# A change to a kernel

A Trainium2 kernel in raw Bass. Each change is traced through the code before it is run; then its result is given, and at the end why.

## The inputs

From the reference program:

~~~python
kernel_name = 'mk_adj_resnorm_d2_adj_r2_afcbfd'
_drawn_inputs = setup_inputs
def setup_inputs(seed: int=0):
    np.random.seed(seed)
    _w = jnp.asarray
    def _rec_inputs():
        import jax
        import jax.numpy as jnp
        _gk = jax.random.key(seed)
        x = -0.0002928 + 1 * jax.random.normal(jax.random.fold_in(_gk, 1), (8, 1024, 128), jnp.float32)
        _a = jax.random.bernoulli(jax.random.fold_in(_gk, 2), 0.0078125, (8, 1024, 1024))
        _a = jnp.logical_or(_a, jnp.swapaxes(_a, -1, -2))
        _a = jnp.logical_or(_a, jnp.eye(1024, dtype=bool))
        adj = _a.astype(jnp.int32)
        return (x, adj)
    x, adj = _rec_inputs()
    def _L0_gnn_setup():
        import jax, jax.numpy as jnp
        import numpy as np
        UNITS = 128
        NUM_HEADS = 8
        HEAD_DIM = UNITS // NUM_HEADS
        B, N = (8, 1024)
        key = jax.random.key(seed)
        ks = jax.random.split(key, 7)
        node_features = jax.random.normal(ks[0], (B, N, UNITS), dtype=jnp.float32)
        adjacency_matrix = jax.random.randint(ks[1], (B, N, N), 0, 2, dtype=jnp.int32)
        s = 1.0 / np.sqrt(UNITS)
        Wq = jax.random.normal(ks[2], (UNITS, UNITS), dtype=jnp.float32) * s
        Wk = jax.random.normal(ks[3], (UNITS, UNITS), dtype=jnp.float32) * s
        Wv = jax.random.normal(ks[4], (UNITS, UNITS), dtype=jnp.float32) * s
        Wo = jax.random.normal(ks[5], (UNITS, UNITS), dtype=jnp.float32) * s
        bo = jnp.zeros((UNITS,), dtype=jnp.float32)
        return {'node_features': node_features, 'adjacency_matrix': adjacency_matrix, 'Wq': Wq, 'Wk': Wk, 'Wv': Wv, 'Wo': Wo, 'bo': bo}
    _L0_gnn_all = _L0_gnn_setup()
    _L0_gnn_in = {k: v for k, v in _L0_gnn_all.items() if k in ('Wq', 'Wk', 'Wv', 'Wo', 'bo')}
    del _L0_gnn_all
    def _L1_gnn_setup():
        import jax, jax.numpy as jnp
        import numpy as np
        B, S, DIN, DOUT = (8, 1024, 128, 128)
        ALPHA = 0.2
        NEG = -9000000000000000.0
        key = jax.random.key(seed)
        k1, k2, k3, k4 = jax.random.split(key, 4)
        x = jax.random.normal(k1, (B, S, DIN), dtype=jnp.float32)
        adj = jax.random.randint(k2, (B, S, S), 0, 2, dtype=jnp.int32)
        limW = float(np.sqrt(6.0 / (DIN + DOUT)))
        lima = float(np.sqrt(6.0 / (2 * DOUT + 1)))
        W = jax.random.uniform(k3, (DOUT, DIN), jnp.float32, -limW, limW)
        a = jax.random.uniform(k4, (1, 2 * DOUT), jnp.float32, -lima, lima)
        return {'x': x, 'adj': adj, 'W': W, 'a': a}
    _L1_gnn_all = _L1_gnn_setup()
    _L1_gnn_in = {k: v for k, v in _L1_gnn_all.items() if k in ('W', 'a')}
    del _L1_gnn_all
    return {'x': x, 'adj': adj, 'L0_gnn_Wq': _L0_gnn_in['Wq'], 'L0_gnn_Wk': _L0_gnn_in['Wk'], 'L0_gnn_Wv': _L0_gnn_in['Wv'], 'L0_gnn_Wo': _L0_gnn_in['Wo'], 'L0_gnn_bo': _L0_gnn_in['bo'], 'L1_gnn_W': _L1_gnn_in['W'], 'L1_gnn_a': _L1_gnn_in['a']}
def setup_inputs(seed=0):
    import zlib
    import numpy as np
    out = dict(_drawn_inputs(seed))
    spreads = {'L0_gnn_bo': (0.0, 0.1)}
    factors = {}
    for name, (base, spread) in spreads.items():
        noise = np.random.default_rng([zlib.crc32(name.encode()), seed]).standard_normal(out[name].shape)
        drawn = base * np.exp(spread * noise) if base else spread * noise
        out[name] = jnp.asarray(drawn.astype(out[name].dtype))
    for name, factor in factors.items():
        out[name] = (out[name] * factor).astype(out[name].dtype)
    return out
~~~

## The kernel

This version passes the check below. Parts that the changes do not touch are left out, as marked.

~~~python
from contextlib import ExitStack
import concourse.bass as bass
from concourse import mybir
ALU = mybir.AluOpType
ACT = mybir.ActivationFunctionType
F32 = mybir.dt.float32
BF16 = mybir.dt.bfloat16
F16 = mybir.dt.float16
I32 = mybir.dt.int32
AX_X = mybir.AxisListType.X
EPS = 1e-5
ALPHA = 0.2
BIG = 2.0 ** 30
FLOOR = -1.0e8
NEG_STEP = 4
KPART = (0, 0, 1, 1, 0, 2)
QPART = (0, 1, 0, 1, 2, 0)
BLOCKS = len(KPART)
UNITS = 64
PAIRED = 12
MASKED_BY = ("ssss" "sssm" "ssss" "ssss"
             "ssmm" "msms" "ssmm" "mssm"
             "sssm" "smsm" "sssm" "ssmm"
             "mssm" "ssdm" "mssm" "sssm")
SP_AT = {
    2: [("xT", 1)], 16: [("raw5", 0)], 17: [("raw6", 0)], 19: [("raw7", 0)],
    23: [("raw0", 1)], 26: [("partsq", 1)],
    30: [("partsk", 1), ("shift", 1)], 31: [("raw1", 1)], 35: [("stackq", 1)], 37: [("stackk", 1)],
    38: [("stackr", 1)], 40: [("store0", -2)], 42: [("x", 0), ("raw2", 1)], 51: [("raw3", 1)], 52: [("raw4", 1)],
    55: [("store1", -2)],
}
PE_AT = {
    0: [("out0", -2)], 3: [("out7", -2)], 6: [("out4", -2)], 7: [("ctx0", -1)], 9: [("out6", -2)], 10: [("out3", -2)],
    11: [("ctx1", -1)], 14: [("out1", -2), ("ctxT", -1)], 15: [("out2", -2)], 17: [("wo", -1), ("out5", -2)],
    19: [("q", 1)], 22: [("k", 1)], 27: [("x1T", -1)], 30: [("cc", 1)], 32: [("h0", -1)], 35: [("fi", -1)],
    39: [("h1", -1)], 62: [("v0", 1)], 63: [("v1", 1)],
}
ACT_AT = {
    2: [("mask1", 0), ("acc2", -1)], 4: [("acc3", -1)], 8: [("mask2", 0)], 12: [("mask3", 0)], 14: [("ctxT", -1)],
    15: [("mask4", 0)], 17: [("mask5", 0)], 19: [("q", 1), ("mask6", 0)], 22: [("k", 1)], 24: [("mask7", 0)],
    26: [("x1T", -1)], 30: [("cc", 1)], 32: [("h0", -1)], 34: [("acc0", 0)], 35: [("fi", -1)], 36: [("acc1", 0)], 39: [("h1", -1)],
    62: [("v0", 1)], 63: [("v1", 1), ("mask0", 1)],
}
POOL_AT = {
    6: [("pow1", -1)], 17: [("pow3", -2)], 22: [("pow2", -2), ("hsum", -1)], 51: [("residual", 0)],
}
DVE_AT = {
    1: [("out7", -2)], 5: [("out4", -2)], 7: [("ctx0", -1)], 9: [("out6", -2), ("out3", -2)], 10: [("ctx1", -1)],
    12: [("out1", -2)], 14: [("out2", -2)], 16: [("wo", -1), ("out5", -2), ("stats1", -1)], 17: [("aggr1", -1)],
    18: [("stats3", -2), ("q0", 1)], 21: [("k0", 1), ("norm1", -1)], 25: [("aggr3", -2)],
    26: [("stats2", -2)], 27: [("cc", 1)], 32: [("xsum", 1)], 34: [("aggr2", -2), ("keep0", -1), ("keep1", -1)],
    35: [("atts0", -1)], 38: [("atts1", -1)], 42: [("atts2", -1)], 45: [("atts3", -1)],
    46: [("atts4", -1)], 54: [("atts5", -1)], 56: [("atts6", -1), ("norm2", -2)], 58: [("atts7", -1)],
    59: [("norm3", -2)], 62: [("out0", -1)],
}
CONTEXT_AFTER = 6
QPARTS = (0, 0, 1)
KPARTS = (0, 1, 0)
GROWN = 2.0 ** 11
SHIFT_GROWN = 2.0 ** 7
OFFSET_BITS = -70
EXPONENT = 40.0
FARTHEST = 60.0
def jobs_at(table, b, pos, batches):
    return [(name, b + off) for name, off in table.get(pos, []) if 0 <= b + off < batches]
def context_at(b, pos, batches):
    me, n = (b, pos - CONTEXT_AFTER) if pos >= CONTEXT_AFTER else (b - 1, pos + UNITS - CONTEXT_AFTER)
    return (me, n // 2) if n % 2 == 0 and 0 <= me < batches else None
def unit_at(u):
    c, n = divmod(u, UNITS // 2)
    t, p = divmod(n, 4)
    return c, t, p
def ring_plan(batches):
    uses = []
    for b in range(-1, batches + 2):
        for pos in range(UNITS):
            if 0 <= b < batches:
                uses.append(("unit", b, pos))
            uses += [(name, me, 0) for name, me in jobs_at(PE_AT, b, pos, batches)
                     if not (me == batches - 1 and name[:3] == "out")]
    slot = {use: i % 3 for i, use in enumerate(uses)}
    holder = {use: uses[i - 3] if i >= 3 else None for i, use in enumerate(uses)}
    return slot, holder, uses[-3:]
def masked_count(b, u):
    return b * (UNITS - MASKED_BY.count("m")) + u + 1 - MASKED_BY[:u + 1].count("m")
def build_fast(nc, sems, needed, x, xT, adjT, Wq, Wk, Wv, Wo, bo, W, a, out):
    B, N, D = x.shape
    H = 8
    HD = D // H
    T = N // 128
    HALF = N // 2
    HG = 4
    NG = H // HG
    CONTEXTS = UNITS // 2
    QW = N // 4
    SCALE = 1.0 / float(HD) ** 0.5
    PAIRS = H // 2
    KROWS = len(KPARTS) * HD
    SROWS = KROWS + 1
    HW = D + 2
    VW = 32
    NORM_WEIGHT = 0.5078125
    TINY = 2.0 ** OFFSET_BITS
    X1_NORM = 1.001 * float(D) ** 0.5
    HIGHEST = X1_NORM * ((1.0 - ALPHA) ** 2 + 1.0) ** 0.5
    WIDEST = X1_NORM * ((1.0 - ALPHA) ** 2 + (1.0 + ALPHA) ** 2) ** 0.5
    STACK_DMAS = 6
    SUMS = 2 * VW + 1
    RAW = 2
    LAST_LAG = 3
    slot, holder, last_uses = ring_plan(B)
    with ExitStack() as ctx:
        def sb(name, shape, dt):
            return ctx.enter_context(nc.sbuf_tensor(name, shape, dt))
        def sem(name):
            return sems.enter_context(nc.semaphore(name))
        slots = [ctx.enter_context(nc.psum_tensor(f"slot{i}", [128, N], F32)) for i in range(3)]
        acc = ctx.enter_context(nc.psum_tensor("acc", [128, N], F32))
        ident = sb("ident", [128, 128], F32)
        ones = sb("ones", [128, 128], F32)
        same = sb("same", [128, 128], BF16)
# ... lines 122 to 143 left out
        masks = [sb(f"mask{i}", [128, T, N], BF16) for i in range(2)]
        qst = [sb(f"qst{i}", [128, PAIRS, N], F16) for i in range(2)]
        kst = [sb(f"kst{i}", [128, PAIRS, N], F16) for i in range(2)]
        vst = [sb(f"vst{i}", [128, T, H, HD + 1], F32) for i in range(2)]
# ... lines 148 to 176 left out
        w_of = turn1[:, D:2 * D]
        dencol = turn1[:, 2 * D:3 * D].rearrange("p (h w) -> p h w", h=HG)
        ctxT = [sb(f"ctxT{g}", [128, N], F32)[:] for g in range(NG)]
        ctxn = turn1[:].rearrange("p (t d) -> p t d", t=T)
        x1T = turn1[:]
        ctxnT = turn2
        fi_all = turn2
        partmem = atts[:, 2:4].rearrange("p q t n -> p (q t n)")
        parts = [[partmem.bitcast(F16)[:, (2 * s + i) * N:(2 * s + i + 1) * N] for i in range(2)] for s in range(2)]
        squares = [partmem.bitcast(BF16)[:, (4 + s) * N:(5 + s) * N] for s in range(2)]
        q_scratch = nc.dram_tensor("q_scratch", [H, 3, HD, N], F16, kind="Internal").ap()
        k_scratch = nc.dram_tensor("k_scratch", [H, 3, HD, N], F16, kind="Internal").ap()
        flag_scratch = nc.dram_tensor("flag_scratch", [1, 128], I32, kind="Internal").ap()
        shift_scratch = nc.dram_tensor("shift_scratch", [H, N], F16, kind="Internal").ap()
        PSUM_JOBS = ["q", "k", "cc", "v0", "v1", "ctx0", "ctx1", "ctxT", "wo", "x1T", "h0", "h1", "fi",
                     *[f"out{k}" for k in range(T)]]
        full = {j: sem(f"{j}_full") for j in ["unit", *PSUM_JOBS]}
        taken = {j: sem(f"{j}_taken") for j in PSUM_JOBS}
        exp_done = sem("exp_done")
        masked = sem("masked")
        contexts_done = sem("contexts_done")
        acc_read = [sem(f"acc{g}_read") for g in range(NG)]
        wqk_in = sem("wqk_in")
        consts_in = sem("consts_in")
        bo_in = sem("bo_in")
        consts_made = sem("consts_made")
        setup_mm = sem("setup_mm")
        setup_copied = sem("setup_copied")
        usq_made = sem("usq_made")
        unorm_mm = sem("unorm_mm")
        unorm_made = sem("unorm_made")
        uroot_made = sem("uroot_made")
        bound_made = sem("bound_made")
        xT_in = sem("xT_in")
        x_in = sem("x_in")
        xb_made = sem("xb_made")
        raw_in = [sem(f"raw{i}_in") for i in range(RAW)]
        masks_made = sem("masks_made")
        part0_made = sem("part0_made")
        parts_out = [sem("q_parts_out"), sem("k_parts_out")]
        kmax_made = sem("kmax_made")
        worst_made = sem("worst_made")
        shift_out = sem("shift_out")
# ... lines 220 to 233 left out
        pool_step = sem("pool_step")
        def slot_of(name, me, u=0):
            return slots[slot[name, me, u]]
        def free_for(name, me, u=0):
            was = holder[name, me, u]
            if was is None:
                return exp_done, 0
            return released(*was)
        def released(job, b, n):
            if job != "unit":
                return taken[job], b + 1
            if MASKED_BY[n] == "d":
                return masked, masked_count(b, n)
            return exp_done, b * UNITS + n + 1
        def attention_of(me, k):
            if me == B - 1:
                return [*slots, acc][k // 2][:, k % 2 * HALF:k % 2 * HALF + D + 1]
            return slot_of(f"out{k}", me)[:, 0:D + 1]
        def weights_of(b, u):
            return weights[:, (b * UNITS + u) % PAIRED]
        def reused(b, u):
            return (b * UNITS + u - PAIRED) // 2 + 1
        block = ctx.enter_context(nc.Block())
        bo_row = bo.rearrange("(o d) -> o d", o=1)
        @block.sync
        def _(sp):
            def load_xT(b):
                if b > 0:
                    for name in ("q", "k", "v0", "v1"):
                        sp.wait_ge(full[name], b)
                    sp.wait_ge(xsum_made, b)
                sp.dma_start(xT_sb[:], xT[b]).then_inc(xT_in, 16)
            def load_x(b):
                if b > 0:
                    sp.wait_ge(x1_made, b)
                sp.dma_start(x_sb[:], x[b].rearrange("(t p) d -> p t d", p=128)).then_inc(x_in, 16)
            def load_raw(b, t):
                if b * T + t >= RAW:
                    sp.wait_ge(masks_made, b * T + t - RAW + 1)
                sp.dma_start(raw[t % RAW][:], adjT[b, t * 128:(t + 1) * 128, :]).then_inc(raw_in[t % RAW], 16)
            def send_parts(b, s):
                if b > 0:
                    sp.wait_ge(stack_in[(b - 1) % 2], ((b - 1) // 2 + 1) * 16 * STACK_DMAS)
                sp.wait_ge(taken["qk"[s]], b + 1)
                for r, i in enumerate(QPARTS if s == 0 else KPARTS):
                    sp.dma_start((q_scratch if s == 0 else k_scratch)[:, r], parts[s][i]).then_inc(parts_out[s], 16)
            def send_shift(b):
                if b > 0:
                    sp.wait_ge(stack_in[(b - 1) % 2], ((b - 1) // 2 + 1) * 16 * STACK_DMAS)
                sp.wait_ge(taken["cc"], b + 1)
                sp.dma_start(shift_scratch, negshift[:]).then_inc(shift_out, 16)
            def load_stack(b, what):
                i = b % 2
                if b > 1:
                    sp.wait_ge(full["unit"], (b - 1) * UNITS)
                if what == "q":
                    sp.wait_ge(parts_out[0], (b + 1) * 48)
# ... lines 291 to 296 left out
                for j in range(2):
# ... lines 298 to 301 left out
                    else:
                        scratch = (q_scratch if what == "q" else k_scratch).rearrange("(p j) i d n -> j (i d) p n", j=2)
                        to = (qst if what == "q" else kst)[i]
                        sp.dma_start(to[at:at + KROWS], scratch[j]).then_inc(stack_in[i], 16)
            def store(b, k):
                sp.wait_ge(y_made[k], b + 1)
                tt = slice(4 * k, 4 * k + 4)
                sp.dma_start(out[b].rearrange("(t p) d -> p t d", p=128)[:, tt], x1[b % 2][:, tt]).then_inc(out_done[b % 2], 16)
# ... lines 310 to 324 left out
            def send_flags():
                sp.wait_ge(too_far_made, 1)
                sp.dma_start(flag_scratch.rearrange("o h -> h o"), too_far[:]).then_inc(flags_out, 16)
                sp.wait_ge(flags_out, 16)
                sp.dma_start(too_far_row[:], flag_scratch).then_inc(flags_in, 16)
# ... lines 330 to 340 left out
                    for name, me in jobs_at(SP_AT, b, pos, B):
                        if not (b == -1 and name in ("xT", "raw0", "raw1")):
                            job(name, me)
                    if b == B - 1 and pos == UNITS - 1:
                        send_flags()
            for i in range(2):
                sp.wait_ge(out_done[i], 32 * len(range(i, B, 2)))
        @block.tensor
        def _(pe):
            kw = dict(start=True, stop=True)
            def unit(b, u):
                c, t, p = unit_at(u)
                ps = slot_of("unit", b, u)
                cols = slice(c * HALF, (c + 1) * HALF)
                if b == 0 and u == 0:
                    pe.wait_ge(consts_made, 2)
                if u == 0:
                    pe.wait_ge(stack_in[b % 2], (b // 2 + 1) * 16 * STACK_DMAS)
                pe.wait_ge(*free_for("unit", b, u))
                by_pe = MASKED_BY[u] == "m"
                for j in range(2):
                    rows = slice(64 * j, 64 * j + SROWS)
                    mm = pe.matmul(ps[:, j * HALF:(j + 1) * HALF], kst[b % 2][rows, p, t * 128:(t + 1) * 128],
                                   qst[b % 2][rows, p, cols], start=True, stop=not by_pe)
                if by_pe:
                    pe.wait_ge(masks_made, b * T + t + 1)
                    for j in range(2):
                        to = slice(j * HALF, (j + 1) * HALF)
                        if u % 2 == 0:
                            for i in range(4):
                                rows = slice(VW * i, VW * (i + 1))
                                mm = pe.matmul(ps[rows, to], same[:, rows], masks[b % 2][:, t, cols], start=False, stop=True)
                        else:
                            mm = pe.matmul(ps[:, to], same[:], masks[b % 2][:, t, cols], start=False, stop=True)
                mm.then_inc(full["unit"], 1)
            def context(b, n):
                c, t, p = unit_at(2 * n)
                g = p // 2
                by = MASKED_BY[2 * n:2 * n + 2]
                if "m" in by:
                    pe.wait_ge(exp_done, b * UNITS + 2 * n + by.rindex("m") + 1)
                if by != "mm":
                    pe.wait_ge(masked, masked_count(b, 2 * n + 1))
                if t == 0:
                    pe.wait_ge(acc_read[g], 2 * b + c)
                    pe.wait_ge(taken["v0"], b + 1)
                    pe.wait_ge(taken["v1"], b + 1)
                    if b == 0 and c == 0 and g == 0:
                        pe.wait_ge(unorm_made, 1)
                bank = slice(g * HALF, (g + 1) * HALF)
                for i in range(HG):
                    mm = pe.matmul(acc[VW * i:VW * i + HD + 1, bank], vst[b % 2][:, t, g * HG + i],
                                   weights_of(b, 2 * n + i // 2)[:, i % 2 * HALF:i % 2 * HALF + HALF],
                                   start=(t == 0), stop=(t == T - 1))
                mm.then_inc(contexts_done, 1)
            def att_of(j, k):
                return atts[:, k // 2, j, k % 2 * 128:k % 2 * 128 + 128]
            begun = []
            def last_outs(me):
                for g in range(NG):
                    pe.wait_ge(acc_read[g], 2 * B)
                for use in last_uses:
                    pe.wait_ge(*released(*use))
                def add_keys(j, first):
                    pe.wait_ge(atts_made, me * T + j + 1)
                    for k in range(first, first + 4):
                        pe.matmul(attention_of(me, k), att_of(j, k), hst[:, j, 1:D + 2], start=(j == 0), stop=False)
                    if j == T - 1:
                        pe.wait_ge(hsum_split, me + 1)
                        for k in range(first, first + 4):
                            pe.matmul(attention_of(me, k), pick[:], hparts[:], start=False,
                                      stop=True).then_inc(full[f"out{k}"], 1)
                for j in range(T + LAST_LAG):
                    if j < T:
                        add_keys(j, 0)
                    if j >= LAST_LAG:
                        add_keys(j - LAST_LAG, 4)
            def job(name, me):
                if name[:3] == "out":
# ... lines 420 to 429 left out
                    for j in range(T):
                        pe.matmul(to, att_of(j, k), hst[:, j, 1:D + 2], start=(j == 0), stop=False)
                    pe.matmul(to, pick[:], hparts[:], start=False, stop=True).then_inc(full[name], 1)
                    return
                ps = slot_of(name, me)
# ... lines 435 to 462 left out
                elif name in ("ctx0", "ctx1"):
                    for g in range(NG):
                        pe.wait_ge(acc_read[g], 2 * me + int(name[3]) + 1)
                    for t in range(4):
                        for g in range(NG):
# ... lines 468 to 470 left out
                elif name == "ctxT":
                    for t in range(T):
                        if t % 4 == 0:
                            pe.wait_ge(taken[f"ctx{t // 4}"], me + 1)
                        mm = pe.transpose(ps[:, t * 128:(t + 1) * 128], ctxn[:, t], ident[:])
                elif name == "wo":
                    pe.wait_ge(taken["ctxT"], me + 1)
                    for t in range(T):
                        mm = pe.matmul(ps[:, t * 128:(t + 1) * 128], ctxnT[:, t * 128:(t + 1) * 128], wo[:], **kw)
# ... lines 480 to 485 left out
                elif name in ("h0", "h1"):
                    if me == B - 1 and name == "h0":
                        keep_busy(ps, 5)
                    pe.wait_ge(taken["x1T"], me + 1)
                    for t in range(4):
                        u = 4 * int(name[1]) + t
# ... lines 492 to 496 left out
                elif name == "fi":
                    pe.wait_ge(taken["x1T"], me + 1)
                    for c in range(2):
                        cols = slice(c * HALF, (c + 1) * HALF)
                        mm = pe.matmul(ps[:, cols], uwide[:], x1T[:, cols], **kw)
                mm.then_inc(full[name], 1)
            def fold_second_layer():
                pe.wait_ge(consts_in, 64)
                pe.wait_ge(consts_made, 2)
                for c in range(2):
                    pe.matmul(acc[:, c * HALF:(c + 1) * HALF], ident[:], turn2[:, c * HALF:(c + 1) * HALF], **kw)
                pe.transpose(acc[:, 0:D], w_of, ident[:])
                pe.matmul(acc[:, D:D + 2], w_of, acol[:], **kw)
                pe.matmul(acc[:, 256:256 + D], w_of, awide, **kw)
                mm = pe.matmul(acc[:, 386:387], dencol.rearrange("p h w -> p (h w)"), ones[:, 0:1], **kw)
                mm.then_inc(setup_mm, 1)
            def keep_busy(to, times):
                for _ in range(times):
                    pe.matmul(to[:, 0:HALF], same[:], masks[(B - 2) % 2][:, 0, 0:HALF], **kw)
# ... lines 516 to 518 left out
            for b in range(-1, B + 2):
                for pos in range(UNITS):
# ... lines 521 to 528 left out
                    if b == -1 and pos == UNITS - 1:
                        pe.wait_ge(usq_made, 1)
                        pe.matmul(acc[:, 384:386], ones[:], usq[:], **kw).then_inc(unorm_mm, 1)
        @block.scalar
        def _(act):
            def exp_unit(b, u):
                ps = slot_of("unit", b, u)
                act.wait_ge(full["unit"], b * UNITS + u + 1)
                if MASKED_BY[u] == "d":
                    to = ps[:]
                else:
                    if b * UNITS + u >= PAIRED:
                        act.wait_ge(contexts_done, reused(b, u))
                    to = weights_of(b, u)
                act.activation(to, ps[:], ACT.Exp, scale=SCALE / GROWN ** 2).then_inc(exp_done, 1)
            def make_mask(b, t):
                if b > 1:
                    act.wait_ge(atts_made, (b - 1) * T)
                m = t % RAW
                act.wait_ge(raw_in[m], (b * (T // RAW) + t // RAW + 1) * 16)
                act.activation(masks[b % 2][:, t], raw[m][:], ACT.Relu, bias=cutoff[:], scale=-BIG).then_inc(masks_made, 1)
            def read_acc(b, k):
                c, g = divmod(k, 2)
                act.wait_ge(contexts_done, b * CONTEXTS + (c + 1) * CONTEXTS // 2 - 1 + g)
                act.wait_ge(taken["v1"], b + 1)
                act.wait_ge(full[f"ctx{c}"], b)
                act.activation(ctxT[g][:, c * HALF:(c + 1) * HALF], acc[:, g * HALF:(g + 1) * HALF],
                               ACT.Identity, bias=vbias[b % 2][:, g:g + 1]).then_inc(acc_read[g], 1)
            def job(name, me):
                if name[:3] == "acc":
                    read_acc(me, int(name[3]))
                    return
                if name[:4] == "mask":
                    make_mask(me, int(name[4]))
                    return
                ps = slot_of(name, me)
                act.wait_ge(full[name], me + 1)
                if name in ("q", "k"):
                    if me > 2:
                        for t in range(4, T):
                            act.wait_ge(full[f"out{t}"], me - 2)
                    s = "qk".index(name)
                    act.activation(parts[s][0], ps[:], ACT.Copy, scale=GROWN)
                    act.activation(squares[s], ps[:], ACT.Square).then_inc(part0_made, 1)
                    return
# ... lines 574 to 577 left out
                elif name in ("v0", "v1"):
                    tt = slice(4 * int(name[1]), 4 * int(name[1]) + 4)
                    if me > 1:
                        act.wait_ge(contexts_done, (me - 1) * CONTEXTS)
                    ins = act.activation(vst[me % 2][:, tt, :, 0:HD],
                                         ps[:, 0:HALF].rearrange("p (t h d) -> p t h d", t=4, h=H), ACT.Copy)
                    if name == "v1":
                        if me > 1:
                            for g in range(NG):
                                act.wait_ge(acc_read[g], 2 * (me - 1))
                        act.wait_ge(unorm_made, 1)
                        ins = act.activation(vbias[me % 2][:], ps[:, HALF:HALF + NG], ACT.Identity, bias=denbias[:], scale=TINY)
                elif name == "ctxT":
# ... lines 591 to 615 left out
                elif name == "fi":
                    act.wait_ge(full["wo"], me + 1)
                    act.wait_ge(bound_made, 1)
                    ins = act.activation(fi_all[:], ps[:], ACT.Exp, bias=bound[:])
                ins.then_inc(taken[name], 1)
            def copy_folded():
                act.wait_ge(setup_mm, 1)
                act.activation(wh[:, 0:D], acc[:, 0:D], ACT.Copy)
                act.activation(wh[:, D:D + 1], acc[:, D + 1:D + 2], ACT.Copy, scale=ALPHA - 1.0)
                act.activation(wh[:, D + 1:D + 2], acc[:, D + 1:D + 2], ACT.Copy)
                act.activation(ucol[:], acc[:, D:D + 2], ACT.Copy)
                act.activation(uwide[:], acc[:, 256:256 + D], ACT.Copy, scale=1.0 - ALPHA).then_inc(setup_copied, 1)
            for b in range(-1, B + 2):
                for pos in range(UNITS):
# ... lines 630 to 636 left out
        def _(pool):
            chain = {"n": 6}
            def link(ins):
                chain["n"] += 1
                ins.then_inc(pool_step, 1)
                pool.wait_ge(pool_step, chain["n"])
# ... lines 643 to 649 left out
            pool.affine_select(out=headsum[:], in_=headsum[:], compare_op=ALU.is_ge, fill=0.0, base=0,
                               pattern=[[-HD, VW]], channel_multiplier=1).then_inc(pool_step, 1)
            pool.wait_ge(pool_step, 3)
            pool.affine_select(out=headsum[:], in_=headsum[:], compare_op=ALU.is_ge, fill=0.0, base=HD - 1,
                               pattern=[[HD, VW]], channel_multiplier=-1).then_inc(pool_step, 1)
            pool.wait_ge(pool_step, 4)
            pool.affine_select(out=same[:], in_=same[:], compare_op=ALU.is_equal, fill=0.0, base=0,
# ... lines 657 to 665 left out
            pool.memset(kst[0][:], GROWN ** 2 / SHIFT_GROWN)
            pool.memset(kst[1][:], GROWN ** 2 / SHIFT_GROWN).then_inc(consts_made, 1)
            def inverse_root(b, k):
                i, tt = (0, slice(0, T)) if k == 0 else (1, slice(4 * k - 4, 4 * k))
                pool.wait_ge(vareps_made[k], b + 1)
                pool.tensor_tensor(rstd[i][:, tt], vareps[i][:, tt], exponent[:, tt], ALU.pow).then_inc(rstd_made[k], 1)
            def split_sum(b):
                pool.wait_ge(taken["h1"], b + 1)
                for t in range(T):
                    pool.wait_ge(full[f"out{t}"], b)
                second, third = slice(VW, 2 * VW), slice(2 * VW, SUMS)
                link(pool.tensor_copy(hparts[:, 1:D + 1], hsum[:]))
                link(pool.tensor_tensor(hrest, hsum[:], hparts[:, 1:D + 1], ALU.subtract))
                link(pool.tensor_copy(hparts[second, 1:D + 1], hrest[second]))
                link(pool.tensor_copy(hparts[third, 1:D + 1], hrest[third]))
                pool.tensor_tensor(hparts[third, 1:D + 1], hrest[third], hparts[third, 1:D + 1],
                                   ALU.subtract).then_inc(hsum_split, 1)
                pool.wait_ge(hsum_split, b + 1)
            def residual(b):
                pool.wait_ge(x_in, (b + 1) * 16)
                pool.tensor_tensor(x_sb[:], x_sb[:], bo_all[:].unsqueeze(1).to_broadcast([128, T, D]),
                                   ALU.add).then_inc(xb_made, 1)
            def job(name, me):
                if name == "hsum":
                    split_sum(me)
                elif name[:3] == "pow":
                    inverse_root(me, int(name[3]) - 1)
                else:
                    residual(me)
            pool.wait_ge(bo_in, 16)
            pool.wait_ge(unorm_made, 1)
            pool.wait_ge(pool_step, 5)
            pool.tensor_tensor(uroot[:], unorm[:], half[:], ALU.pow).then_inc(uroot_made, 1)
# ... lines 699 to 703 left out
        def _(dve):
            chain = {"n": 0}
            def link(ins):
                chain["n"] += 1
                ins.then_inc(dve_step, 1)
                dve.wait_ge(dve_step, chain["n"])
            def mask_unit(b, u):
                c, t, p = unit_at(u)
                to = weights_of(b, u)
                dve.wait_ge(masks_made, b * T + t + 1)
                dve.wait_ge(exp_done, b * UNITS + u + 1)
                if MASKED_BY[u] == "s":
                    at = to
                else:
                    if b * UNITS + u >= PAIRED:
                        dve.wait_ge(contexts_done, reused(b, u))
                    at = slot_of("unit", b, u)[:]
                dve.scalar_tensor_tensor(out=to.rearrange("p (j n) -> p j n", j=2),
                                         in0=masks[b % 2][:, t, c * HALF:(c + 1) * HALF].unsqueeze(1).to_broadcast([128, 2, HALF]),
                                         scalar=0.0, in1=at.rearrange("p (j n) -> p j n", j=2), op0=ALU.is_equal,
                                         op1=ALU.mult).then_inc(masked, 1)
            def sum_atts(b, j):
                if j == 0:
                    dve.wait_ge(parts_out[0], min(b + 3, B) * 48)
                    dve.wait_ge(parts_out[1], min(b + 3, B) * 48)
                    dve.wait_ge(full["cc"], min(b + 3, B))
                    for t in range(T):
                        dve.wait_ge(full[f"out{t}"], b)
                    dve.wait_ge(taken["fi"], b + 1)
                if j % 4 == 0:
                    dve.wait_ge(taken[f"h{j // 4}"], b + 1)
                dve.scalar_tensor_tensor(out=atts[:, :, j, :], in0=fi_all[:].rearrange("p (q n) -> p q n", q=4),
                                         scalar=hst[:, j, 0:1],
                                         in1=masks[b % 2][:, j].rearrange("p (q n) -> p q n", q=4), op0=ALU.max,
                                         op1=ALU.mult).then_inc(atts_made, 1)
            def keep_mask(b, k):
                dve.wait_ge(exp_done, (b + 1) * UNITS)
                at = masks[b % 2][:, 4 * k:4 * k + 4]
                link(dve.tensor_scalar(at, at, 0.0, None, ALU.is_equal))
            def make_mask(b, t):
                if b > 1:
                    dve.wait_ge(atts_made, (b - 1) * T)
                m = t % RAW
                dve.wait_ge(raw_in[m], (b * (T // RAW) + t // RAW + 1) * 16)
                dve.tensor_scalar(masks[b % 2][:, t], raw[m][:], 0, BIG, ALU.is_le, ALU.mult).then_inc(masks_made, 1)
            def split(b, s):
                name = "qk"[s]
                dve.wait_ge(full[name], b + 1)
                dve.wait_ge(part0_made, 2 * b + s + 1)
                if b > 2:
                    for t in range(4, T):
                        dve.wait_ge(full[f"out{t}"], b - 2)
                dve.scalar_tensor_tensor(out=parts[s][1], in0=slot_of(name, b)[:], scalar=GROWN, in1=parts[s][0],
                                         op0=ALU.mult, op1=ALU.subtract).then_inc(taken[name], 1)
            def divide_contexts(b, k):
                name = f"ctx{k}"
                dve.wait_ge(full[name], b + 1)
                view = slot_of(name, b)[:].rearrange("p (t h d) -> p t h d", t=4, h=H)
                tt = slice(4 * k, 4 * k + 4)
                dve.wait_ge(full["h0"], b)
                dve.wait_ge(full["h1"], b)
                dve.wait_ge(full["fi"], b)
                link(dve.reciprocal(rden[:, tt], view[:, :, :, HD]))
                dve.tensor_tensor(ctxn[:, tt].rearrange("p t (h d) -> p t h d", h=H), view[:, :, :, 0:HD],
                                  rden[:, tt].unsqueeze(3).to_broadcast([128, 4, H, HD]), ALU.mult).then_inc(taken[name], 1)
            def layer_norm_stats(i, tt, src):
                for t in tt:
                    ins = dve.bn_stats(stats[i][:, t], src[:, t])
                link(ins)
            def layer_norm_aggr(i, k, tt):
                dve.memset(carrier[:], 0.0)
                for t in tt:
                    ins = dve.bn_aggr(meanvar[i][:, t], stats[i][:, t])
                link(ins)
                at = slice(tt[0], tt[-1] + 1)
                dve.tensor_scalar(vareps[i][:, at], meanvar[i][:, at, 1], EPS, None, ALU.add).then_inc(vareps_made[k], 1)
            def normalise(b, i, k, tt, src, dst, done):
                dve.wait_ge(rstd_made[k], b + 1)
                for t in tt:
                    ins = dve.tensor_scalar(dst[:, t], src[:, t], meanvar[i][:, t, 0:1], rstd[i][:, t:t + 1],
                                            ALU.subtract, ALU.mult)
                ins.then_inc(done, 1)
            def add_residual(b):
                dve.wait_ge(full["wo"], b + 1)
                dve.wait_ge(xb_made, b + 1)
                dve.tensor_tensor(y[:].rearrange("p t d -> p (t d)"), slot_of("wo", b)[:],
                                  x_sb[:].rearrange("p t d -> p (t d)"), ALU.add).then_inc(taken["wo"], 1)
                dve.wait_ge(taken["wo"], b + 1)
            def add_attention(b, k):
                name = f"out{k}"
                dve.wait_ge(full[name], b + 1)
                ps = attention_of(b, k)
                link(dve.reciprocal(rout[:, k:k + 1], ps[:, 0:1]))
                dve.scalar_tensor_tensor(out=x1[b % 2][:, k], in0=ps[:, 1:D + 1], scalar=rout[:, k:k + 1],
                                         in1=x1[b % 2][:, k], op0=ALU.mult, op1=ALU.add).then_inc(taken[name], 1)
            def job(name, me):
                if name[:4] == "mask":
                    make_mask(me, int(name[4]))
                elif name == "xsum":
                    dve.wait_ge(xT_in, (me + 1) * 16)
                    dve.wait_ge(full["v1"], me)
                    dve.tensor_reduce(xsum[:], xT_sb[:], AX_X, ALU.add).then_inc(xsum_made, 1)
                elif name in ("q0", "k0"):
                    split(me, "qk".index(name[0]))
                elif name == "cc":
                    dve.wait_ge(full["cc"], me + 1)
                    dve.wait_ge(taken["cc"], me)
                    link(dve.tensor_reduce(widest[:], slot_of("cc", me)[0:2 * VW], AX_X, ALU.max))
                    dve.tensor_scalar(negkmax[:], widest[VW:VW + H], -SHIFT_GROWN, SHIFT_GROWN * EXPONENT / SCALE, ALU.mult, ALU.add).then_inc(kmax_made, 1)
                    dve.wait_ge(kmax_made, me + 1)
                    dve.scalar_tensor_tensor(out=worst[:, me:me + 1], in0=widest[0:H], scalar=-SHIFT_GROWN, in1=negkmax[:],
# ... lines 815 to 831 left out
                elif name[:5] == "stats":
                    k = int(name[5]) - 2
                    for t in range(4 * k, 4 * k + 4):
                        dve.wait_ge(taken[f"out{t}"], me + 1)
                    layer_norm_stats(1, range(4 * k, 4 * k + 4), x1[me % 2])
                elif name[:4] == "aggr":
# ... lines 838 to 844 left out
            SECOND_NORM = ("stats2", "aggr2", "norm2", "stats3", "aggr3", "norm3")
            def last_rows():
                for k in range(2):
                    for t in range(4 * k, 4 * k + 4):
                        job(f"out{t}", B - 1)
                    job(f"stats{k + 2}", B - 1)
                    job(f"aggr{k + 2}", B - 1)
                for k in range(2):
                    job(f"norm{k + 2}", B - 1)
            def find_too_far():
                dve.wait_ge(worst_made, B)
                link(dve.tensor_reduce(worst[:, B:B + 1], worst[:, 0:B], AX_X, ALU.min))
                link(dve.tensor_scalar(worst[:, B:B + 1], worst[:, B:B + 1], 1.0 / SHIFT_GROWN,
                                       2.0 * (FARTHEST - EXPONENT / SCALE / 2.0), ALU.mult, ALU.add))
                link(dve.tensor_tensor(margin[0:H], margin[0:H], worst[:, B:B + 1], ALU.min))
                dve.tensor_scalar(too_far[:], margin[:], 0.0, None, ALU.is_lt).then_inc(too_far_made, 1)
            dve.memset(dencol, 0.0)
            dve.memset(wvpad[:], 0.0)
# ... lines 863 to 868 left out
            def spread_weights():
                dve.wait_ge(consts_in, 64)
                dve.tensor_copy(wvpad[:, :, :, 0:HD], wv[:].rearrange("p (g h d) -> p g h d", g=NG, h=HG))
                dve.tensor_copy(awide, acol[:, 0:1].to_broadcast([D, D])).then_inc(consts_made, 1)
            def square_folded():
                dve.wait_ge(setup_copied, 1)
                dve.tensor_tensor(usq[:], ucol[:], ucol[:], ALU.mult).then_inc(usq_made, 1)
            def read_folded():
                dve.wait_ge(unorm_mm, 1)
                dve.tensor_reduce(unorm[:], acc[:, 384:386], AX_X, ALU.add)
                dve.tensor_copy(denbias[:], acc[:, 386:387]).then_inc(unorm_made, 1)
            def bound_logits():
                dve.wait_ge(uroot_made, 1)
                dve.tensor_scalar(bound[:], uroot[:], -HIGHEST / 2.0, EXPONENT / 2.0, ALU.mult, ALU.add)
                dve.tensor_scalar(margin[:], uroot[:], -WIDEST, FARTHEST, ALU.mult, ALU.add).then_inc(bound_made, 1)
                dve.wait_ge(bound_made, 1)
# ... lines 885 to 905 left out
def build_exact(nc, sems, needed, x, xT, adj, adjT, Wq, Wk, Wv, Wo, bo, W, a, out):
    B, N, D = x.shape
    H = 8
    HD = D // H
    T = N // 128
    HALF = N // 2
    CH = T // 2
    HG = 4
    NG = H // HG
    SCALE = 1.0 / float(HD) ** 0.5
    KROWS = BLOCKS * HD
    SROWS = KROWS + 3
    HW = D + 3
    VW = 32
    with ExitStack() as ctx:
        def sb(name, shape, dt):
            return ctx.enter_context(nc.sbuf_tensor(f"exact_{name}", shape, dt))
        def sem(name):
            return sems.enter_context(nc.semaphore(f"exact_{name}"))
        slots = [ctx.enter_context(nc.psum_tensor(f"exact_slot{i}", [128, N], F32)) for i in range(3)]
        acc = ctx.enter_context(nc.psum_tensor("exact_acc", [128, N], F32))
# ... lines 927 to 950 left out
        qst = sb("qst", [SROWS, H, N], BF16)
        kst = sb("kst", [SROWS, H, N], BF16)
        vst = sb("vst", [128, T, H, VW], F32)
# ... lines 954 to 959 left out
        ctxT = sb("ctxT", [128, NG, N], F32)
# ... lines 961 to 968 left out
        x1T = sb("x1T", [D, N], F32)
# ... lines 970 to 981 left out
        scratch = nc.dram_tensor("exact_parts_scratch", [2, 3, H, HD, N], BF16, kind="Internal").ap()
        negscratch = nc.dram_tensor("exact_neg_scratch", [3, H * T, 128], BF16, kind="Internal").ap()
# ... lines 984 to 994 left out
        def free_for(b, job):
            return slot_free[slot_of[job]], b * uses[slot_of[job]] + use_of[job]
        def full(b, job):
            return slot_full[slot_of[job]], b * uses[slot_of[job]] + use_of[job] + 1
        def read_by(b, job):
            return slot_free[slot_of[job]], b * uses[slot_of[job]] + use_of[job] + 1
        def alone(eng, at):
            eng.memset(carrier[:, at:at + 1], 0.0)
# ... lines 1003 to 1020 left out
        acc_read = sem("acc_read")
# ... lines 1022 to 1035 left out
        DVE_STEPS = 46
        SETUP_STEPS = 1
# ... lines 1038 to 1040 left out
        def _(sp):
            run = sp.value_load(needed[:], min_val=0, max_val=1)
            with sp.If(run > 0):
# ... lines 1044 to 1048 left out
                def batch(b):
# ... lines 1050 to 1068 left out
                    for r in range(BLOCKS):
                        rows = slice(r * HD, (r + 1) * HD)
                        sp.dma_start(qst[rows], scratch[0, QPART[r]].rearrange("h d n -> d h n")).then_inc(stacks_in, 16)
                        sp.dma_start(kst[rows], scratch[1, KPART[r]].rearrange("h d n -> d h n")).then_inc(stacks_in, 16)
                    sp.wait_ge(negparts_made, b + 1)
                    for i in range(3):
# ... lines 1075 to 1085 left out
        def _(pe):
            run = pe.value_load(needed[:], min_val=0, max_val=1)
            with pe.If(run > 0):
# ... lines 1089 to 1095 left out
                def batch(b):
# ... lines 1097 to 1133 left out
                    def scores(g, t, i):
                        h = g * HG + i
                        job = ("unit", g, t, i)
                        pe.wait_ge(*free_for(b, job))
                        ps = slots[slot_of[job]]
                        for c in range(2):
                            cols = slice(c * HALF, (c + 1) * HALF)
                            pe.matmul(ps[:, cols], identb[:], biasT[:, t, cols], start=True, stop=False)
                            mm = pe.matmul(ps[:, cols], kst[:, h, t * 128:(t + 1) * 128], qst[:, h, cols],
                                           start=False, stop=True)
                        mm.then_inc(slot_full[slot_of[job]], 1)
                    def context(g, t):
                        quad = g * T + t
                        for i in range(HG):
                            pe.wait_ge(*read_by(b, ("unit", g, t, i)))
                        if t == 0:
                            pe.wait_ge(acc_read, b * NG + g)
                        for c in range(2):
                            cols = slice(c * HALF, (c + 1) * HALF)
                            for i in range(HG):
                                mm = pe.matmul(acc[VW * i:VW * (i + 1), cols], vst[:, t, g * HG + i],
                                               weights[:, (HG * quad + i) % 8, cols],
                                               start=(t == 0), stop=(t == T - 1))
                        mm.then_inc(units_used, HG)
                    quads = [(g, t) for g in range(NG) for t in range(T)]
                    for n, (g, t) in enumerate(quads):
# ... lines 1160 to 1338 left out
                def link(ins):
                    steps[0] += 1
                    ins.then_inc(dve_step, 1)
                    dve.wait_ge(dve_step, base[0] + steps[0])
# ... lines 1343 to 1499 left out
def kernel(x, adj, L0_gnn_Wq, L0_gnn_Wk, L0_gnn_Wv, L0_gnn_Wo, L0_gnn_bo, L1_gnn_W, L1_gnn_a):
# ... lines 1501 to 1513 left out
    for name, v in ins.items():
        arrays[f"in_{name}"] = v
        args.append(nc.dram_tensor(f"in_{name}", v.shape, mybir.dt.from_np(v.dtype), kind="ExternalInput").ap())
    args.append(nc.dram_tensor("out_0", x.shape, F32, kind="ExternalOutput").ap())
    x_, xT, adj_, adjT, *rest = args
    with ExitStack() as outer:
        needed = outer.enter_context(nc.sbuf_tensor("needed", [1, 1], I32))
# ... lines 1521 to 1525 left out
~~~

## The check

Each version is built for the chip and then run in the instruction-level simulator with its race detector on. The run must end, and the outputs must be finite and agree with the reference within bounds. A version can fail by a data race, a semaphore race, a deadlock, NaN or inf, wrong values, a read of memory that it has not written, or a refusal by the build. The simulator fills memory that was never written with NaN and refuses most reads of bytes that still belong to an earlier tile.

## Change 1, to the kernel above

~~~diff
--- before.py
+++ after.py
@@ -36,9 +36,9 @@
     39: [("h1", -1)], 62: [("v0", 1)], 63: [("v1", 1)],
 }
 ACT_AT = {
-    2: [("mask1", 0), ("acc2", -1)], 4: [("acc3", -1)], 8: [("mask2", 0)], 12: [("mask3", 0)], 14: [("ctxT", -1)],
+    2: [("mask1", 0), ("acc2", -1), ("acc3", -1)], 8: [("mask2", 0)], 12: [("mask3", 0)], 14: [("ctxT", -1)],
     15: [("mask4", 0)], 17: [("mask5", 0)], 19: [("q", 1), ("mask6", 0)], 22: [("k", 1)], 24: [("mask7", 0)],
-    26: [("x1T", -1)], 30: [("cc", 1)], 32: [("h0", -1)], 34: [("acc0", 0)], 35: [("fi", -1)], 36: [("acc1", 0)], 39: [("h1", -1)],
+    26: [("x1T", -1)], 30: [("cc", 1)], 32: [("h0", -1)], 35: [("fi", -1), ("acc0", 0), ("acc1", 0)], 39: [("h1", -1)],
     62: [("v0", 1)], 63: [("v1", 1), ("mask0", 1)],
 }
 POOL_AT = {
@@ -53,7 +53,7 @@
     46: [("atts4", -1)], 54: [("atts5", -1)], 56: [("atts6", -1), ("norm2", -2)], 58: [("atts7", -1)],
     59: [("norm3", -2)], 62: [("out0", -1)],
 }
-CONTEXT_AFTER = 6
+CONTEXT_AFTER = 8
 QPARTS = (0, 0, 1)
 KPARTS = (0, 1, 0)
 GROWN = 2.0 ** 11
@@ -65,7 +65,7 @@
     return [(name, b + off) for name, off in table.get(pos, []) if 0 <= b + off < batches]
 def context_at(b, pos, batches):
     me, n = (b, pos - CONTEXT_AFTER) if pos >= CONTEXT_AFTER else (b - 1, pos + UNITS - CONTEXT_AFTER)
-    return (me, n // 2) if n % 2 == 0 and 0 <= me < batches else None
+    return (me, n // 4, n % 4 // 2) if n % 2 == 0 and 0 <= me < batches else None
 def unit_at(u):
     c, n = divmod(u, UNITS // 2)
     t, p = divmod(n, 4)
@@ -92,6 +92,7 @@
     HG = 4
     NG = H // HG
     CONTEXTS = UNITS // 2
+    ROWS = 64
     QW = N // 4
     SCALE = 1.0 / float(HD) ** 0.5
     PAIRS = H // 2
@@ -252,7 +253,7 @@
         def weights_of(b, u):
             return weights[:, (b * UNITS + u) % PAIRED]
         def reused(b, u):
-            return (b * UNITS + u - PAIRED) // 2 + 1
+            return 2 * ((b * UNITS + u - PAIRED) // 4 + 1)
         block = ctx.enter_context(nc.Block())
         bo_row = bo.rearrange("(o d) -> o d", o=1)
         @block.sync
@@ -359,39 +360,43 @@
                 pe.wait_ge(*free_for("unit", b, u))
                 by_pe = MASKED_BY[u] == "m"
                 for j in range(2):
-                    rows = slice(64 * j, 64 * j + SROWS)
-                    mm = pe.matmul(ps[:, j * HALF:(j + 1) * HALF], kst[b % 2][rows, p, t * 128:(t + 1) * 128],
-                                   qst[b % 2][rows, p, cols], start=True, stop=not by_pe)
+                    rows = slice(ROWS * j, ROWS * j + SROWS)
+                    for i in range(4):
+                        keys = slice(t * 128 + VW * i, t * 128 + VW * (i + 1))
+                        mm = pe.matmul(ps[VW * i:VW * (i + 1), j * HALF:(j + 1) * HALF], kst[b % 2][rows, p, keys],
+                                       qst[b % 2][rows, p, cols], start=True, stop=not by_pe)
                 if by_pe:
                     pe.wait_ge(masks_made, b * T + t + 1)
-                    for j in range(2):
-                        to = slice(j * HALF, (j + 1) * HALF)
-                        if u % 2 == 0:
-                            for i in range(4):
-                                rows = slice(VW * i, VW * (i + 1))
-                                mm = pe.matmul(ps[rows, to], same[:, rows], masks[b % 2][:, t, cols], start=False, stop=True)
-                        else:
-                            mm = pe.matmul(ps[:, to], same[:], masks[b % 2][:, t, cols], start=False, stop=True)
+                    for j, head in ((0, 0), (1, 1), (1, 0), (0, 1)):
+                        rows = slice(ROWS * j, ROWS * (j + 1))
+                        for i in (2 * j, 2 * j + 1):
+                            part = slice(VW * i, VW * (i + 1))
+                            mm = pe.matmul(ps[part, head * HALF:(head + 1) * HALF], same[rows, part],
+                                           masks[b % 2][rows, t, cols], start=False, stop=True)
                 mm.then_inc(full["unit"], 1)
-            def context(b, n):
-                c, t, p = unit_at(2 * n)
-                g = p // 2
-                by = MASKED_BY[2 * n:2 * n + 2]
-                if "m" in by:
-                    pe.wait_ge(exp_done, b * UNITS + 2 * n + by.rindex("m") + 1)
-                if by != "mm":
-                    pe.wait_ge(masked, masked_count(b, 2 * n + 1))
-                if t == 0:
-                    pe.wait_ge(acc_read[g], 2 * b + c)
-                    pe.wait_ge(taken["v0"], b + 1)
-                    pe.wait_ge(taken["v1"], b + 1)
-                    if b == 0 and c == 0 and g == 0:
-                        pe.wait_ge(unorm_made, 1)
-                bank = slice(g * HALF, (g + 1) * HALF)
-                for i in range(HG):
-                    mm = pe.matmul(acc[VW * i:VW * i + HD + 1, bank], vst[b % 2][:, t, g * HG + i],
-                                   weights_of(b, 2 * n + i // 2)[:, i % 2 * HALF:i % 2 * HALF + HALF],
-                                   start=(t == 0), stop=(t == T - 1))
+            def context(b, n, crossed):
+                c, t, _ = unit_at(4 * n)
+                if not crossed:
+                    by = MASKED_BY[4 * n:4 * n + 4]
+                    if "m" in by:
+                        pe.wait_ge(exp_done, b * UNITS + 4 * n + by.rindex("m") + 1)
+                    if by != "mmmm":
+                        pe.wait_ge(masked, masked_count(b, 4 * n + 3))
+                    if t == 0:
+                        for g in range(NG):
+                            pe.wait_ge(acc_read[g], 2 * b + c)
+                        if c == 0:
+                            pe.wait_ge(taken["v0"], b + 1)
+                            pe.wait_ge(taken["v1"], b + 1)
+                            if b == 0:
+                                pe.wait_ge(unorm_made, 1)
+                for g in range(NG):
+                    j = g ^ crossed
+                    rows = slice(ROWS * j, ROWS * (j + 1))
+                    for i in range(HG):
+                        mm = pe.matmul(acc[VW * i:VW * i + HD + 1, g * HALF:(g + 1) * HALF], vst[b % 2][rows, t, g * HG + i],
+                                       weights_of(b, 4 * n + 2 * g + i // 2)[rows, i % 2 * HALF:i % 2 * HALF + HALF],
+                                       start=(t == 0 and not crossed), stop=(t == T - 1 and crossed == 1))
                 mm.then_inc(contexts_done, 1)
             def att_of(j, k):
                 return atts[:, k // 2, j, k % 2 * 128:k % 2 * 128 + 128]
@@ -549,7 +554,7 @@
                 act.activation(masks[b % 2][:, t], raw[m][:], ACT.Relu, bias=cutoff[:], scale=-BIG).then_inc(masks_made, 1)
             def read_acc(b, k):
                 c, g = divmod(k, 2)
-                act.wait_ge(contexts_done, b * CONTEXTS + (c + 1) * CONTEXTS // 2 - 1 + g)
+                act.wait_ge(contexts_done, b * CONTEXTS + (c + 1) * CONTEXTS // 2)
                 act.wait_ge(taken["v1"], b + 1)
                 act.wait_ge(full[f"ctx{c}"], b)
                 act.activation(ctxT[g][:, c * HALF:(c + 1) * HALF], acc[:, g * HALF:(g + 1) * HALF],
~~~

### Trace

1. The diff, hunk by hunk.
- `ACT_AT`: `acc3` moves from 4 to 2, behind `acc2`; `acc0` (34) and `acc1` (36) both move to 35, behind `fi`.
- `CONTEXT_AFTER` goes from 6 to 8.
- `context_at` returns `(me, n // 4, n % 4 // 2)`: a group of four units and a `crossed` flag.
- `ROWS = 64` is new.
- `reused` gives an even `contexts_done` value, two per group of four units.
- `unit`: score matmuls become M=32 pieces, and PE masking becomes K=64, M=32 pieces over `same` and `masks`.
- `context`: K=64 halves of `vst` and `weights`, two groups per call, into both banks of `acc`.
- `read_acc`: waits for `(c + 1) * CONTEXTS // 2` in both groups.

2. Scores. Does `start=True` on a 32-partition piece spoil another piece? On trn2 the Trainium skill's PSUM page makes the zero region one 2 KiB bank times the quadrants written. Each of four `i` owns one quadrant of bank `j`, so every piece clears only itself. K is `SROWS` = 3*16+1 = 49, at rows 0 and 64. Together the pieces produce all 128 keys.

3. PE mask. The order is `(0,0),(1,1),(1,0),(0,1)` as (row half, head). Row half 0 writes partitions 0–63 of bank 0, half 1 writes 64–127 of bank 1, half 1 writes 64–127 of bank 0, then half 0 writes 0–63 of bank 1. Each bank and quadrant gets exactly one mask matmul. `same[rows, part]` holds the diagonal block for those partitions, because parts `2*j` and `2*j+1` lie inside rows 64j to 64j+63. Within the mask sequence the two row halves never address one quadrant. Could a mask piece meet a score piece from the other row half? `(1,0)` lands where score half 0 wrote, but `(1,1)` and score half 1 lie ahead of it on its own rows; `(0,1)` has `(0,0)` ahead likewise. No overlap is shown there.

4. Context arithmetic. With `crossed=0`, group 0 uses rows 0–63 into bank 0 and group 1 uses rows 64–127 into bank 1; `crossed=1` swaps the halves. Both halves of the contraction are thus added. Only `t == 0 and not crossed` starts, and four `i` write four separate quadrants. Weights index `4*n + 2*g + i//2` names the pairs p = 2g and 2g+1, as before. The sums stay complete.

5. Counts. Per batch, n = 0, 2, ..., 62 gives 32 calls, so `CONTEXTS` = 32 still holds. `reused` for unit 12 is 2, for 15 is 2, for 16 is 4, for 54 is 22. Group G finishes at PE position 4G+10: positions 10, 14 and 50 for those. Each lies at least two positions ahead of the unit that needs it, so the weight ring is released in time. 64 and 12 are multiples of 4, so batch boundaries do not shift the groups.

6. Reads by the contexts. Group n waits for `exp_done` of its last "m" unit and for `masked_count(b, 4*n+3)`. The last unit 4n+3 is five positions behind the call at 4n+8, which matches the earlier lag. The crossed call follows on the same queue, so the same waits cover it. The caller of `context_at` is left out, so whether it unpacks three values is not visible; nothing rests on it.

7. Does moving the accumulator reads fit the later contexts? For `acc0` and `acc1` the wait is now 32b+16. The 16th call is n=30, at PE position 38, while ACT asks at position 35. PE's ring order there is U34, U35, fi, U36, U37, U38. The holders are U36←U34, U37←U35, U38←fi. If ACT runs exp U35 before its jobs, and `fi` stands first in the list, all three holders are released before ACT blocks. PE reaches 38, so this pair closes under that loop order.

8. The second pair: `acc2` and `acc3` wait for 32b+32. The final call is n=62, position 70, that is position 6 of the next batch. ACT asks at position 2. Before the change `acc2` needed 31 calls (n=60, position 66, next position 2) and `acc3` needed the one at next position 4, so ACT and PE positions coincided. Now PE must run four positions ahead.

9. Following that in batch 2, where `out0` and `out7` of batch 0 exist. `ring_plan` gives U0, out0, U1, U2, U3, out7, U4, U5, U6, out4. With three slots, U4←U2, U5←U3, U6←out7. `released` for U3 (`MASKED_BY[3]` = "s") is `exp_done` 2*64+4. ACT sits in `act.wait_ge(contexts_done, ...)` at position 2, with exp U3 still behind it in its own queue. PE therefore stops at U5's `free_for`, before position 6, where the last context of the preceding batch is issued. ACT waits for PE and PE for ACT.

10. Batch 1 has no out jobs: U5←U2 and U6←U3. If a position issues its unit before its context, PE already stops at U6; if the context comes first, batch 1 passes and batch 2 stops as in step 9. DVE cannot break the cycle, because only ACT increments `exp_done`. The ACT loop's own lines are left out. The cycle assumes that unit `pos` is exponentiated at `pos`; only an ACT that exponentiates ahead of its job table would avoid it.

11. Weighing. The arithmetic, PSUM flags, tile halves and weight reuse hold. The schedule of `acc2` and `acc3` is the fault: it asks for a context four positions ahead, across a three-slot ring that needs a later exp of the same engine. The cycle would come up on every schedule. The forecast is a hang, with the unseen ACT loop as the remaining doubt.

Verdict before the run: it deadlocks (chance of passing: 30 in 100).

### Result

The version failed with a data race.

~~~text
PsumBankConflict: PSUM bank conflict (core 0): PE WRITE(slot0) and the earlier PE WRITE(slot0) both use PSUM bank 0, partitions 64-95, and nothing orders them: the earlier instruction is PE instruction #93 and engine PE is only synchronized with PE instructions through #74. PSUM collision: two Tensor Engine matmuls from different row tiles (stationary operands at SBUF partitions 0 and 64, tiling mode 64x32) write the same PSUM bank quadrant (partitions 64-95 and 64-95) without ordering. The PE array runs different row tiles of one tiling mode concurrently; on trn2 this is NRT error 1004 (PSUM_COLLISION) at 4 or more fp32 columns per matmul and silently wrong sums at 1-2 columns.
Prior Instruction I-598 :  PE Matmult out=[dt.float32@slot0_set+65536:[[1024, 32], [1, 512]]] in=[dt.float16@qst0_set+3072:[[4096, 49], [1, 512]], dt.float16@kst0_set+3264:[[4096, 49], [1, 32]]] start_tensor_calc=True stop_tensor_calc=False tile_size=(64, 32) tile_position=(0, 64) 
Current Instruction I-609 :  PE Matmult out=[dt.float32@slot0_set+65536:[[1024, 32], [1, 512]]] in=[dt.bfloat16@mask0_set+525312:[[8192, 64], [1, 512]], dt.bfloat16@same_set+8256:[[128, 64], [1, 32]]] start_tensor_calc=False stop_tensor_calc=True tile_size=(64, 32) tile_position=(64, 64) 
~~~

## Trying a fix

The earlier write, I-598, reads `kst0` from partition 0: unit 7's `j=0`, `i=2` score piece. The current one, I-609, reads `same` and `mask0` from partition 64: its `(1, 0)` mask piece. Both write bank 0, partitions 64-95. Step 3 relied on queue order, which does not separate row tiles of one mode; "through #74" fits unit 4, whose exp freed the slot. The four-pair loop over `same[rows, part]` set it off.

A repair can leave the 64x32 mode, or put a wait or an explicit drain between the two. K=128, M=32 masks leave it without another semaphore and keep the split scores. `context` repeats the slip: `crossed` calls change row tile on an `acc` bank, so each needs the preceding call's `contexts_done` or an explicit drain. The early accumulator reads of steps 7-9 also move to the final calls' positions.

~~~diff
--- before.py
+++ after.py
@@ -37,7 +37,7 @@
 }
 ACT_AT = {
-    2: [("mask1", 0), ("acc2", -1), ("acc3", -1)], 8: [("mask2", 0)], 12: [("mask3", 0)], 14: [("ctxT", -1)],
+    2: [("mask1", 0)], 6: [("acc2", -1), ("acc3", -1)], 8: [("mask2", 0)], 12: [("mask3", 0)], 14: [("ctxT", -1)],
     15: [("mask4", 0)], 17: [("mask5", 0)], 19: [("q", 1), ("mask6", 0)], 22: [("k", 1)], 24: [("mask7", 0)],
-    26: [("x1T", -1)], 30: [("cc", 1)], 32: [("h0", -1)], 35: [("fi", -1), ("acc0", 0), ("acc1", 0)], 39: [("h1", -1)],
+    26: [("x1T", -1)], 30: [("cc", 1)], 32: [("h0", -1)], 35: [("fi", -1)], 38: [("acc0", 0), ("acc1", 0)], 39: [("h1", -1)],
     62: [("v0", 1)], 63: [("v1", 1), ("mask0", 1)],
 }
@@ -368,13 +368,13 @@
                 if by_pe:
                     pe.wait_ge(masks_made, b * T + t + 1)
-                    for j, head in ((0, 0), (1, 1), (1, 0), (0, 1)):
-                        rows = slice(ROWS * j, ROWS * (j + 1))
-                        for i in (2 * j, 2 * j + 1):
+                    for head in range(2):
+                        for i in range(4):
                             part = slice(VW * i, VW * (i + 1))
-                            mm = pe.matmul(ps[part, head * HALF:(head + 1) * HALF], same[rows, part],
-                                           masks[b % 2][rows, t, cols], start=False, stop=True)
+                            mm = pe.matmul(ps[part, head * HALF:(head + 1) * HALF], same[:, part],
+                                           masks[b % 2][:, t, cols], start=False, stop=True)
                 mm.then_inc(full["unit"], 1)
             def context(b, n, crossed):
                 c, t, _ = unit_at(4 * n)
+                pe.wait_ge(contexts_done, b * CONTEXTS + 2 * n + crossed)
                 if not crossed:
                     by = MASKED_BY[4 * n:4 * n + 4]
~~~

The K=128 mask uses another tiling mode than the scores, as in the passing kernel. Each context call waits for `b * CONTEXTS + 2 * n + crossed`, a count that earlier PE calls alone supply, so it cannot block itself. Reads at 6 and 38 meet the last contexts and precede the next starts at 8 and 40. The unseen loop orders and 64-row context matmuls, which the first stop hid, remain the risk; a pass is likely. Chance of passing: 77 in 100.

The patched version passed the check.

The pass confirms that the parts of the patch together satisfy the check; the version was not run on a chip. The mask patch cures the fault: full-row mask pieces leave the scores' tiling mode, as the earlier kernel's did. It gives up the 64-row mask halves; the `context` wait gives up overlap between successive calls. The need for that wait and for the moved accumulator reads was not tested alone, and the latter rests on left-out loops.

## Why change 1 failed

The rule comes from the message and from the Trainium skill's PSUM page: different row tiles of one tiling mode may run concurrently, must not write one bank quadrant together, and software must order them. Before the change, the two score row tiles wrote different banks, and every mask matmul contracted all 128 rows of `same`, which is another mode.

Overlap would harm a chip: error 1004 at 512 columns. How often this pair would overlap was not measured.

The trace in hindsight. Step 3 went wrong. It saw that "`(1,0)` lands where score half 0 wrote" and then closed the question because `(1,1)` and score half 1 come earlier "on its own rows". That orders row tile 64 with itself and says nothing of row tile 0. The same gap is left for `(0,1)`, which lands where score half 1 wrote in bank 1. Step 11 repeated the error in saying that the "tile halves" hold, and its forecast of a hang was not how the version failed.

Step 4 passed over the same hazard: `j = g ^ crossed` sends both row halves into the same `acc` quadrants in successive calls. The patched version adds a wait on `contexts_done` there; no run shows that the checker would have flagged it.

The cycle of steps 8 to 10 is neither confirmed nor refuted: the race, in batch 0, came before batch 2. The patched version moves `acc2` and `acc3` to 6 and `acc0` and `acc1` to 38, the positions of the contexts that they wait for. Under the trace's own assumption PE then no longer has to run four positions ahead, so that cycle does not form there.

To carry over. When a change makes matmuls use different row tiles, such as row halves at partitions 0 and 64, list for each PSUM bank quadrant the row tiles that write it. Between writes from different row tiles of one tiling mode, require a semaphore wait that shows the earlier write complete or an explicit PE drain, put both on one row tile, move one of them to another bank or quadrant, or give one of them another tiling mode; PE program order alone does not order them.
